# A change to a kernel

A Trainium2 kernel in raw Bass. Each change is traced through the code before it is run; then its result is given, and at the end why.

## The inputs

From the reference program:

~~~python
kernel_name = 'mk_xattn_seq_d4_seqx_r8_687a22'
~~~

The reference program's inputs, by name, type and shape:

~~~text
x: float32 [4, 256, 256]
ctx_2048: float32 [4, 64, 256]
mask_BxS2_ik0: int32 [4, 64]
mask_BxS2_bf1: bool [4, 64]
L0_xattn_q_w: float32 [256, 256]
L0_xattn_q_b: float32 [256]
L0_xattn_kv_w: float32 [256, 512]
L0_xattn_kv_b: float32 [512]
L0_xattn_out_w: float32 [256, 256]
L0_xattn_out_b: float32 [256]
L0_xattn_postnorm_w: float32 [256]
L0_xattn_mlp_w1: float32 [256, 1024]
L0_xattn_mlp_b1: float32 [1024]
L0_xattn_mlp_w2: float32 [1024, 256]
L0_xattn_mlp_b2: float32 [256]
L1_xattn_ln1_scale: float32 [256]
L1_xattn_ln1_offset: float32 [256]
L1_xattn_wq1: float32 [256, 2048]
L1_xattn_bq1: float32 [2048]
L1_xattn_wk1: float32 [256, 2048]
L1_xattn_bk1: float32 [2048]
L1_xattn_wv1: float32 [256, 2048]
L1_xattn_bv1: float32 [2048]
L1_xattn_wo1: float32 [2048, 256]
L1_xattn_bo1: float32 [256]
L1_xattn_bias_k1: float32 [1, 1, 16, 128]
L1_xattn_bias_v1: float32 [1, 1, 16, 128]
L1_xattn_ln2_scale: float32 [256]
L1_xattn_ln2_offset: float32 [256]
L1_xattn_wq2: float32 [256, 2048]
L1_xattn_bq2: float32 [2048]
L1_xattn_wk2: float32 [256, 2048]
L1_xattn_bk2: float32 [2048]
L1_xattn_wv2: float32 [256, 2048]
L1_xattn_bv2: float32 [2048]
L1_xattn_wo2: float32 [2048, 256]
L1_xattn_bo2: float32 [256]
L1_xattn_bias_k2: float32 [1, 1, 16, 128]
L1_xattn_bias_v2: float32 [1, 1, 16, 128]
L1_xattn_ln_mlp_scale: float32 [256]
L1_xattn_ln_mlp_offset: float32 [256]
L1_xattn_w_fc1: float32 [256, 1024]
L1_xattn_b_fc1: float32 [1024]
L1_xattn_w_fc2: float32 [1024, 256]
L1_xattn_b_fc2: float32 [256]
L2_xattn_ln1_w: float32 [256]
L2_xattn_ln1_b: float32 [256]
L2_xattn_q_w: float32 [256, 256]
L2_xattn_q_b: float32 [256]
L2_xattn_k_w: float32 [256, 256]
L2_xattn_k_b: float32 [256]
L2_xattn_v_w: float32 [256, 256]
L2_xattn_v_b: float32 [256]
L2_xattn_cproj_w: float32 [256, 256]
L2_xattn_cproj_b: float32 [256]
L2_xattn_ln2_w: float32 [256]
L2_xattn_ln2_b: float32 [256]
L2_xattn_fc_w: float32 [256, 1024]
L2_xattn_fc_b: float32 [1024]
L2_xattn_proj_w: float32 [1024, 256]
L2_xattn_proj_b: float32 [256]
L3_xattn_ln1_scale: float32 [256]
L3_xattn_ln1_offset: float32 [256]
L3_xattn_wq1: float32 [256, 2048]
L3_xattn_bq1: float32 [2048]
L3_xattn_wk1: float32 [256, 2048]
L3_xattn_bk1: float32 [2048]
L3_xattn_wv1: float32 [256, 2048]
L3_xattn_bv1: float32 [2048]
L3_xattn_wo1: float32 [2048, 256]
L3_xattn_bo1: float32 [256]
L3_xattn_bias_k1: float32 [1, 1, 16, 128]
L3_xattn_bias_v1: float32 [1, 1, 16, 128]
L3_xattn_ln2_scale: float32 [256]
L3_xattn_ln2_offset: float32 [256]
L3_xattn_wq2: float32 [256, 2048]
L3_xattn_bq2: float32 [2048]
L3_xattn_wk2: float32 [256, 2048]
L3_xattn_bk2: float32 [2048]
L3_xattn_wv2: float32 [256, 2048]
L3_xattn_bv2: float32 [2048]
L3_xattn_wo2: float32 [2048, 256]
L3_xattn_bo2: float32 [256]
L3_xattn_bias_k2: float32 [1, 1, 16, 128]
L3_xattn_bias_v2: float32 [1, 1, 16, 128]
L3_xattn_ln_mlp_scale: float32 [256]
L3_xattn_ln_mlp_offset: float32 [256]
L3_xattn_w_fc1: float32 [256, 1024]
L3_xattn_b_fc1: float32 [1024]
L3_xattn_w_fc2: float32 [1024, 256]
L3_xattn_b_fc2: float32 [256]
~~~

## The kernel

This version passes the check below. Parts that the changes do not touch are left out, as marked.

~~~python
import numpy as np
from contextlib import ExitStack
import concourse.bass as bass
from concourse import mybir
F32 = mybir.dt.float32
F32R = mybir.dt.float32r
I32 = mybir.dt.int32
U8 = mybir.dt.uint8
ACT = mybir.ActivationFunctionType
ALU = mybir.AluOpType
AX = mybir.AxisListType
P = 128
D = 256
DH = D // P
B = 4
S = 256
C = 64
TOK = B * S
TILES = TOK // P
H = 16
PAIRS = H // 2
HD = 16
HK = 128
# ... lines 24 to 30 stand in the diff
WO = 3 * D + 1
VT0 = 5
ATTN = [("L1", 1), ("L1", 2), ("L3", 1), ("L3", 2)]
COLS = {}
def _col(name, n):
    COLS[name] = (sum(w for _, w in COLS.values()), n)
# ... lines 37 to 39 left out
for _l in ("L1", "L3"):
    _col(f"{_l}_ln_mlp_scale", DH)
    _col(f"{_l}_ln_mlp_offset", DH)
    _col(f"{_l}_b_fc1", FT)
_col("L0_q_b", DH)
_col("L0_k_b", DH)
_col("L0_v_b", DH)
_col("L0_postnorm_w", DH)
_col("L0_mlp_b1", FT)
_col("L2_ln1_w", DH)
# ... lines 50 to 56 stand in the diff
_col("zero", DH)
NCOLS = sum(w for _, w in COLS.values())
ROWS = ["L0_out_b", "L0_mlp_b2", "L1_b_fc2", "L2_cproj_b", "L2_proj_b", "L3_b_fc2"]
UPDATES = [("L0", TILES), ("M0", B), ("T0", TILES), ("T1", TILES), ("M1", B),
           ("L2", TILES), ("M2", B), ("T2", TILES), ("T3", TILES), ("M3", B)]
def rows_before(phase):
    n = 0
    for name, k in UPDATES:
        if name == phase:
            return n
        n += k
    return n
# ... lines 69 to 75 left out
def build(nc, t):
    ctx = ExitStack()
    with ctx:
        def sb(name, shape, dt=F32):
            return ctx.enter_context(nc.sbuf_tensor(name, shape, dt))
        def sem(name):
            return ctx.enter_context(nc.semaphore(name))
        x = sb("x", [P, TILES, D])
        ctxT = sb("ctxT", [P, 2, DH, B * C])
        cols = sb("cols", [P, NCOLS])
        brow = sb("brow", [P, len(ROWS), D])
# ... lines 87 to 92 stand in the diff
        mask_f = sb("mask_f", [P, B * C])
        mask0 = sb("mask0", [P, B * C], F32R)
        mask2 = sb("mask2", [1, B * C])
        def overlay(name, shape, dt):
            with nc.sbuf_tensor(name, shape, dt) as tile:
                return tile
        arena_r = overlay("arena_r", [P, 16384], F32R)
        arena = sb("arena", [P, 16384])
# ... lines 101 to 113 left out
        K0 = first_r[:, :].rearrange("p (m j n) -> p m j n", m=2, j=4)
        PN = H * C + H
        prob = sb("prob", [P, 2, PN])
        wq = sb("wq", [P, 2, 2, D], F32R)
# ... lines 118 to 132 stand in the diff
        wp2 = ring[:, 0:2, 0:4 * D]
        vw2 = ring[:, 2, 0:4 * D].rearrange("p (w d n) -> p w d n", w=2, d=DH)
        w1L = overlay("w1L", [P, DH, F], F32R)
        w1 = sb("w1", [P, DH, F])
        w2L = overlay("w2L", [P, FT, D], F32R)
        w2 = sb("w2", [P, FT, D])
# ... lines 139 to 153 left out
        pT = pT_all[:, 0:2 * 8 * P].rearrange("p (k c n) -> p k c n", k=2, c=8)
        early_slots = pT_all[:, :].rearrange("p (k n) -> p k n", k=4)
        def pT0(n):
# ... lines 157 to 159 left out
            if k == 4:
                return arena[:, 1024:1024 + VT0 * P]
            at = 2 * 4 * KEYS0 + (k - 5) * VT0 * P
            return late_slots[:, at:at + VT0 * P]
        mx = sb("mx", [P, 2, H])
        mx2 = sb("mx2", [P, 2, H])
        sm = sb("sm", [P, 2, H])
# ... lines 167 to 173 stand in the diff
        hidH = arena_r[:, 5632:9728].rearrange("p (k f n) -> p k f n", k=2, f=FT)
        ps = ctx.enter_context(nc.psum_tensor("ps", [P, 8, 512], F32))
        spare_k = nc.dram_tensor("spare_k", (B, 2, 2, P, KEYS0), F32).ap()
        spare_q = nc.dram_tensor("spare_q", (B, 2, 2, P, S), F32).ap()
# ... lines 178 to 188 left out
        pool_set = sem("pool_set")
# ... lines 190 to 193 left out
        proj_ps = sem("proj_ps")
# ... lines 195 to 232 left out
        z_ready = sem("z_ready")
        zT_ps = sem("zT_ps")
        h_ready = sem("h_ready")
        s_ps = sem("s_ps")
        s_used = sem("s_used")
# ... lines 238 to 242 left out
        e_ready = sem("e_ready")
        rinv_ready = sem("rinv_ready")
        p_ready = sem("p_ready")
        pT_ps = sem("pT_ps")
# ... lines 247 to 259 stand in the diff
        zm_ready = sem("zm_ready")
        zmT_ps = sem("zmT_ps")
        hm_ready = sem("hm_ready")
# ... lines 263 to 268 left out
        hid_ready = sem("hid_ready")
        f2_ps = sem("f2_ps")
        dve_step = sem("dve_step")
        def col(name, i=0, n=1):
            at = COLS[name][0] + i
            return cols[:, at:at + n]
        PASSES = ((0, 0), (0, 1), (1, 0))
# ... lines 276 to 286 stand in the diff
        JOBS = [("kc", m) for m in range(4)] + [("vc", b) for b in range(B)]
        NJ = len(JOBS)
        def step0(n):
            return n // 16, 4 * (n // 8 % 2) + n % 4, n // 4 % 2
        def base0_out(t):
            bank = 7 - t if t < 4 else 7
# ... lines 293 to 300 left out
        def _(sp):
# ... lines 302 to 306 left out
            sp.dma_start(bo[:, :, :], t["bo"]).then_inc(in_vec, 16)
            sp.dma_start(arena[:, 10752:11264].rearrange("p (d n) -> p d n", d=DH), t["vw0"]).then_inc(in_vw0, 16)
            def load_mlp(l):
                if l > 0:
                    sp.wait_ge(rows_done, rows_before(f"M{l - 1}") + B)
# ... lines 312 to 323 left out
            def spread0(b, m):
# ... lines 325 to 342 left out
                for block, part in enumerate((0, 0, 1)):
                    for e in range(2):
                        at = 32 * block + 16 * e
# ... lines 346 to 351 left out
            sp.wait_ge(pool_set, 1)
            sp.dma_start(first_q[96:97, :].bitcast(F32).rearrange("p (k n) -> p k n", n=P),
                         ones[96:97, :].unsqueeze(1).broadcast_to([1, 32, P])).then_inc(row_set, 16)
# ... lines 355 to 365 left out
            sp.wait_ge(s0_ps, TILES * PAIRS)
# ... lines 367 to 372 left out
            sp.dma_start(vw2, t["vw2"]).then_inc(in_l2, 16)
            sp.wait_ge(rows_done, rows_before("M1"))
            sp.dma_start(ctxD, t["ctxD"]).then_inc(in_l2, 16)
            load_mlp(2)
            sp.wait_ge(rows_done, rows_before("M2"))
# ... lines 378 to 380 left out
            for b in range(B):
                sp.wait_ge(rows_done, rows_before("M3") + b + 1)
# ... lines 383 to 385 left out
        def _(pool):
            g = nc.gpsimd
            g.memset(ones[:, :], 1.0).then_inc(pool_set, 1)
# ... lines 389 to 400 stand in the diff
                g.tensor_tensor(dst[:, n, :], x[:, n, :], brow[:, ROWS.index(name), :], ALU.add).then_inc(xb_ready, 1)
            pool.wait_ge(in_vec, 64)
            def keys(a, heads):
                scale, shift = lnb[:, a % 2, 0, 0:D], lnb[:, a % 2, 1, 0:D]
                for h in heads:
                    n = a * H + h
                    k = n % 2
                    if h == 0:
                        pool.wait_ge(in_ln, 16 * (a + 1))
                        g.tensor_tensor(shift, shift, scale, ALU.subtract).then_inc(g_ready, 1)
# ... lines 411 to 413 left out
                    g.tensor_tensor(u[:, k, :], ring[:, n % RING, 512:768], scale, ALU.mult).then_inc(u_ready, 1)
# ... lines 415 to 419 left out
                    else:
                        pool.wait_ge(vacc_ready, n)
                        g.tensor_tensor(vacc[:, :], vacc[:, :], vpart[:, k, :], ALU.add).then_inc(vacc_ready, 1)
            def split_weights(l, j):
# ... lines 424 to 435 left out
                else:
                    pool.wait_ge(w_step, 8 * l + c + 1)
                    g.tensor_tensor(wL, w, wH.bitcast(F32), ALU.subtract).then_inc(w_split, 1)
# ... lines 439 to 459 left out
            def tokens(a):
                for n in range(TILES):
# ... lines 462 to 466 left out
                    pool.wait_ge(z_ready, SEQ[a] * TILES + n + 1)
                    g.tensor_tensor(x[:, n, :], x[:, n, :], crow[:, :], ALU.add).then_inc(xb_ready, 1)
                    pool.wait_ge(rinv_ready, 8 * a + n + 1)
                    pm = prob[:, k, 0:HALF].rearrange("p (h c) -> p h c", c=C)
# ... lines 471 to 477 left out
            def mlp_rows(l, name):
                for b in range(B):
# ... lines 480 to 485 left out
                    for pair in range(FT // 2):
                        two = slice(2 * pair, 2 * pair + 2)
                        pool.wait_ge(hid_ready, (l * B + b) * FT + 2 * pair + 2)
                        g.tensor_tensor(hidL[:, (b + 1) % 2, two, :], hid[:, (b + 1) % 2, two, :], hidH[:, b % 2, two, :].bitcast(F32),
# ... lines 490 to 501 stand in the diff
            keys(0, range(2))
            power("T0", 2, 1)
            keys(0, range(2, H))
# ... lines 505 to 513 left out
            for n in range(TILES):
                if n + 2 < TILES:
                    power("L2", n + 2, 1)
                pool.wait_ge(z_ready, 2 * TILES + n + 1)
# ... lines 518 to 536 left out
        def _(pe):
            mm = nc.tensor.matmul
            def project():
                for n, (kind, i) in enumerate(JOBS):
# ... lines 541 to 543 left out
                    if kind == "kc":
                        for d in range(DH):
                            mm(o[:, 0:B * C], wp2[:, d, 512 + i * P:512 + (i + 1) * P], ctxT[:, 0, d, :],
                               start=(d == 0), stop=False)
# ... lines 548 to 555 stand in the diff
                if b >= 1:
                    pe.wait_ge(hm_ready, n)
                for d in range(DH):
                    for u in range(2):
                        at = d * 256 + u * P
                        last = nc.tensor.transpose(ps[:, turn_bank(l, b), at:at + P],
                                                   z[:, k, u, d * P:(d + 1) * P], ident[:, :])
                last.then_inc(zmT_ps, 1)
            def up(l, b, fs):
                n, k = l * B + b, b % 2
                if fs[0] == 0:
                    pe.wait_ge(hs_ready, n + 1)
                    if b == 0:
                        pe.wait_ge(w_split, 8 * l + 4)
                for f in fs:
                    if b >= 1 and f % 2 == 0:
                        pe.wait_ge(hid_ready, (n - 1) * FT + f + 2)
                    block = slice(f * P, (f + 1) * P)
                    o = up_slot(l, b, f)
                    for d in range(DH):
                        mm(o, w1H[:, d, block], hH[:, k, d, :], start=(d == 0), stop=False)
                        mm(o, w1H[:, d, block], hL[:, k, d, :], start=False, stop=False)
                        last = mm(o, w1L[:, d, block], hH[:, k, d, :], start=False, stop=(d == 1))
                    last.then_inc(f1_ps, 1)
                    if f == FT // 2 - 1 and 1 <= b < B - 1:
                        turn_m(l, b + 1)
            def down(l, b):
# ... lines 583 to 585 left out
                else:
                    pe.wait_ge(rows_done, rows_before(f"M{l}") + b)
                for u in range(2):
                    at = slice(u * P, (u + 1) * P)
                    for f in range(FT):
                        if u == 0 and f % 2 == 0:
                            pe.wait_ge(hidL_ready, (n * FT + f) // 2 + 1)
# ... lines 593 to 597 left out
            def attend0():
# ... lines 599 to 607 left out
                def values_of(b, j):
                    o = v0_out(b, j)
                    if j < 2:
                        for v in range(2):
                            for d in range(DH):
                                at = C * j + v * P
# ... lines 614 to 646 left out
                def values(n):
                    pe.wait_ge(pt0_ready, n + 4)
                    if n % 16 == 0:
                        pe.wait_ge(v0_ready, 3 * (n // 16) + 3)
                    if n % 8 == 0 and n > 0:
                        pe.wait_ge(o0_ready, n // 8)
                    for c in range(VT0):
                        for i in range(n, n + 4):
                            b, r, u = step0(i)
                            at = slice(32 * (r % 4), 32 * (r % 4) + 32)
                            last = mm(ps[at, 6, u * P:(u + 1) * P], V0[:, b, c, r, :], pT0(i)[:, c * P:(c + 1) * P],
                                      start=(c == 0), stop=(c == VT0 - 1))
                    last.then_inc(pv0_ps, 1)
                def output(g):
                    if g == 0:
                        pe.wait_ge(in_w0, 16 * 4)
                    pe.wait_ge(o0_ready, 2 * (g // 2 + 1))
                    bank = 6 if g == TILES - 2 else 7
                    for d in range(DH):
                        last = mm(ps[:, bank, 256:512], oT0[:, g // 2 % 2, g % 2, d, :], ow0[:, d, :],
                                  start=(d == 0), stop=(d == 1))
                    last.then_inc(o_ps, 1)
                def aside(step, b):
# ... lines 670 to 682 left out
                    elif step == 6 and b >= 1:
                        pe.wait_ge(rows_done, 2 * (b - 1) + 1)
                        output(2 * (b - 1) + 1)
                    elif step == 8 and more:
                        if b >= 1:
                            pe.wait_ge(rows_done, 2 * b)
# ... lines 689 to 741 left out
            def turn_z(tile, n):
                k, at = tile % 2, 256 if tile == 1 else 0
                pe.wait_ge(z_ready, n + 1)
                if n >= 1 and tile != 1:
                    pe.wait_ge(h_ready, n)
# ... lines 747 to 749 left out
                last.then_inc(zT_ps, 1)
            def keys(a, seq):
                l, i = ATTN[a]
                def products(h):
# ... lines 754 to 765 left out
                    if h == 0:
                        pe.wait_ge(rows_done, rows_before(f"T{a}"))
# ... lines 768 to 781 left out
            def tokens(a, seq):
                base = seq * TILES
                pe.wait_ge(a_act, H * (a + 1))
                def constant_row():
                    pe.wait_ge(vacc_ready, H * (a + 1))
                    mm(ps[:, 6, 0:D], ones[:, :], vacc[:, :], start=True, stop=False)
                    mm(ps[:, 6, 0:D], ones[0:1, :], bo[:, a, :], start=False, stop=True).then_inc(crow_ps, 1)
                def scores(g):
                    n, k, b = base + g, g % 2, g // 2
                    pe.wait_ge(h_ready, n + 1)
# ... lines 792 to 794 left out
                    elif g >= 2:
                        pe.wait_ge(s_used, n - 1)
                    sl = slice(2 * (b % 2), 2 * (b % 2) + 2)
                    for half in range(2):
# ... lines 799 to 803 left out
                        last.then_inc(s_half if half == 0 else s_ps, 1)
# ... lines 805 to 814 left out
                def output(g):
                    n, k, b = base + g, g % 2, g // 2
                    pe.wait_ge(pT_act, n + 1)
                    if g == 0:
                        pe.wait_ge(crow_ready, a + 1)
                    else:
                        pe.wait_ge(rows_done, rows_before(f"T{a}") + g)
                    for c in range(PAIRS):
                        last = mm(ps[:, 6, 0:D], pT[:, k, c, :], VW[:, b, c, :], start=(c == 0), stop=(c == PAIRS - 1))
                    last.then_inc(o_ps, 1)
# ... lines 825 to 828 left out
                for i in range(1, TILES + 1):
# ... lines 830 to 833 left out
                    if i + 1 < TILES:
                        if a % 2 == 1 and i == TILES - 2:
                            pe.wait_ge(h_ready, base + TILES)
                            turn_m(a, 0)
                        scores(i + 1)
                    elif a % 2 == 1:
                        if i == TILES - 1:
                            turn_m(a, 1)
                            pe.wait_ge(s_used, base + TILES - 1)
                            up(a, 0, range(0, 4))
                        else:
                            pe.wait_ge(s_used, base + TILES)
                            up(a, 0, range(4, FT))
                    else:
                        if i == TILES - 1:
                            pe.wait_ge(s_used, base + TILES - 1)
# ... lines 850 to 854 left out
            def attend2(seq):
                base = seq * TILES
                pe.wait_ge(rows_done, rows_before("L2"))
# ... lines 858 to 861 left out
                def queries(g):
                    pe.wait_ge(h_ready, base + g + 1)
                    if g >= 1:
                        pe.wait_ge(q_ready, g)
                    for m in range(4):
                        for d in range(DH):
                            last = mm(ps[:, 4, m * P:(m + 1) * P], wp2[:, d, m * P:(m + 1) * P], hT[:, g % 2, d, 0:P],
                                      start=(d == 0), stop=(d == 1))
                    last.then_inc(q_ps, 1)
# ... lines 871 to 878 stand in the diff
                    pe.wait_ge(e_ready, n + 1)
                    pe.wait_ge(pT_act, n)
                    for c in range(PAIRS):
                        last = nc.tensor.transpose(ps[:, 5 + c // 4, (c % 4) * P:(c % 4 + 1) * P],
                                                   prob[:, k, c * P:(c + 1) * P], ident[:, :])
                    last.then_inc(pT_ps, 1)
# ... lines 885 to 947 stand in the diff
                    if i == 1 and l == 2:
                        up(l, i, range(0, 6))
                        pe.wait_ge(rows_done, rows_before(f"M{l}"))
                        up(l, i, range(6, FT))
                    elif i < B:
                        up(l, i, range(FT))
                    elif l % 2 == 0:
                        pe.wait_ge(hid_ready, (base + B - 1) * FT + 4)
                        heads_kv(l, 0)
                        heads_kv(l, 1)
                    if i == 1:
                        pe.wait_ge(rows_done, rows_before(f"M{l}"))
# ... lines 960 to 975 left out
        def job_out(eng, copy, n):
            kind, i = JOBS[n]
            o = ps[:, n % 7, :]
            if kind == "kc":
# ... lines 980 to 986 stand in the diff
            copy(VC[0:C, i, :, 0, 0:HD], ov[0:C, :, 0, :], None)
            return copy(VC[C:P, i, :, 1, 0:HD], ov[C:P, :, 1, :], None)
        @block.scalar
        def _(act):
            a_ = nc.scalar.activation
            def copy(out, in_, bias):
                if bias is None:
                    return a_(out, in_, ACT.Copy)
                return a_(out, in_, ACT.Identity, bias=bias)
            act.wait_ge(pool_set, 1)
            a_(mx2[:, 0, 0:1], ones[:, 0:1], ACT.Exp)
            act.wait_ge(in_vec, 64)
            def base0(t):
                m, w = t // 2 % 2, t % 2
                b, at = t // 4, slice(KEYS0, KEYS0 + S) if w else slice(0, KEYS0)
# ... lines 1002 to 1006 left out
                a_(HL[:, m, 0, at], base0_out(t), ACT.Identity,
                   bias=qb0[:, m:m + 1] if w else col("L0_k_b", m)).then_inc(base_copied, 1)
# ... lines 1009 to 1018 left out
            def exp0(n):
# ... lines 1020 to 1024 left out
                for e in range(2):
                    last = a_(prob0[:, n % 4, e * KEYS0:(e + 1) * KEYS0], ps[:, 2 * (n % 2) + e, 0:KEYS0], ACT.Exp,
                              bias=nb[:, n % 2, e:e + 1], scale=-1.0, accum_out=sm[:, n % 2, e:e + 1])
                last.then_inc(p0_ready, 1)
            def values0(half):
                b, d = half // 2, half % 2
                act.wait_ge(pv0_ps, 2 * (half + 1))
                if b >= 2 and d == 0:
# ... lines 1033 to 1044 stand in the diff
                   ("L3_ln_mlp_scale", "L3_ln_mlp_offset", "L3_b_fc1", ACT.Gelu))
            def turned_m(l, b):
                n, k = l * B + b, b % 2
                scale, offset, _, _ = MLP[l]
                act.wait_ge(zmT_ps, n + 1)
                for dst in (hT, hH):
                    for d in range(DH):
                        last = a_(dst[:, k, d, :], ps[:, turn_bank(l, b), d * 256:(d + 1) * 256], ACT.Identity,
                                  scale=col(scale, d), bias=col(offset, d))
                last.then_inc(hm_ready, 1)
            def gelus(l, b, fs):
                n = l * B + b
                _, _, bias, gelu = MLP[l]
                for f in fs:
                    if f % 2 == 0:
                        act.wait_ge(f1_ps, n * FT + f + 2)
                    a_(hidH[:, b % 2, f, :], up_slot(l, b, f), gelu, bias=col(bias, f))
                    a_(hid[:, (b + 1) % 2, f, :], up_slot(l, b, f), gelu, bias=col(bias, f)).then_inc(hid_ready, 1)
# ... lines 1063 to 1091 left out
            def plus_one(n):
                at = 256 if n % TILES == 1 else 0
                act.wait_ge(zT_ps, n + (2 if n % TILES == 0 else 1))
                a_(hT[:, n % 2, :, 0:P], ps[:, 7, at:at + D].rearrange("p (d n) -> p d n", d=DH), ACT.Identity,
                   bias=ones[:, 0:1]).then_inc(h_ready, 1)
            def scaled(n, scale, offset, bank=7):
                k = n % 2
                act.wait_ge(zT_ps, n + 1)
# ... lines 1100 to 1102 left out
                last.then_inc(h_ready, 1)
# ... lines 1104 to 1108 left out
            def keys(a, seq):
# ... lines 1110 to 1112 left out
                for step in range(H + 1):
                    n = a * H + step
                    k = n % 2
                    if step < H:
# ... lines 1117 to 1119 left out
                        a_(KT[:, k, 0, :], ps[:, k, 0:B * C], ACT.Identity, bias=kvd[:, 0, n:n + 1]).then_inc(k_ready, 1)
                        if n >= 2:
                            act.wait_ge(vw_ps, n - 1)
                        a_(VT[:, k, :], ps[:, k, 256:512], ACT.Identity, bias=kvd[:, 1, n:n + 1]).then_inc(v_ready, 1)
# ... lines 1124 to 1140 left out
            def tokens(a, seq):
# ... lines 1142 to 1150 left out
                for g in range(TILES):
                    n, k = base + g, g % 2
                    act.wait_ge(sub_half, 8 * a + g + 1)
                    a_(prob[:, k, 0:HALF], prob[:, k, 0:HALF], ACT.Exp, scale=-scale).then_inc(e_half, 1)
                    act.wait_ge(s_used, n + 1)
                    a_(prob[:, k, HALF:H * C], prob[:, k, HALF:H * C], ACT.Exp, scale=-scale)
                    act.wait_ge(mx2_ready, 8 * a + g + 1)
                    a_(prob[:, k, H * C:PN], mx2[:, k, :], ACT.Exp, scale=-scale).then_inc(e_ready, 1)
# ... lines 1159 to 1162 left out
                    if a % 2 == 1 and g == TILES - 2:
                        turned_m(a, 0)
                if a % 2 == 1:
                    turned_m(a, 1)
                    gelus(a, 0, range(0, 4))
                turned_p(TILES - 1)
                if a % 2 == 1:
# ... lines 1170 to 1183 stand in the diff
                            last = a_(pT[:, k, 4 * half:4 * half + 4, :],
                                      ps[:, 5 + half, :].rearrange("p (c n) -> p c n", c=4), ACT.Copy)
                        last.then_inc(pT_act, 1)
                    if i < TILES:
                        n, k = base + i, i % 2
# ... lines 1189 to 1205 stand in the diff
            tokens(0, 0)
            keys(1, 1)
            tokens(1, 1)
            mlp(1)
# ... lines 1210 to 1217 left out
        def _(dve):
            v = nc.vector
            steps = [0]
            def link(ins):
                steps[0] += 1
                ins.then_inc(dve_step, 1)
                dve.wait_ge(dve_step, steps[0])
            def copy(out, in_, bias):
                if bias is None:
                    return v.tensor_copy(out, in_)
                return v.tensor_scalar(out, in_, bias, None, ALU.add)
            v.memset(Q0[0:96, :, :, :, :].bitcast(F32), 0.0).then_inc(q0_set, 1)
            dve.wait_ge(in_base, 32)
            v.tensor_scalar(w0[:, 1, :, :], w0[:, 1, :, :], -1.0 / HD, None, ALU.mult).then_inc(w0_scaled, 1)
            dve.wait_ge(in_vec, 64)
            v.tensor_scalar(qb0[:, :], col("L0_q_b", 0, DH), -1.0 / HD, None, ALU.mult).then_inc(w0_scaled, 1)
            at_k, at_bias = COLS["L1_bk1"][0], COLS["L1_bias_k1"][0]
            v.tensor_tensor(kvd[:, :, :].rearrange("p w n -> p (w n)"), cols[:, at_k:at_k + 8 * H],
                            cols[:, at_bias:at_bias + 8 * H], ALU.subtract).then_inc(kvd_ready, 1)
# ... lines 1237 to 1239 left out
            v.tensor_scalar(mask2[:, :], mask2[:, :], 0.0, MASKED, ALU.is_equal, ALU.mult).then_inc(mask_ready, 1)
            def split0(t):
                m, w = t // 2 % 2, t % 2
                at = slice(KEYS0, KEYS0 + S) if w else slice(0, KEYS0)
                dve.wait_ge(base_copied, t + 1)
                v.scalar_tensor_tensor(HL[:, m, 1, at], base0_out(t),
                                       qb0[:, m:m + 1] if w else col("L0_k_b", m), HL[:, m, 0, at].bitcast(F32),
                                       ALU.add, ALU.subtract).then_inc(hl_ready, 1)
# ... lines 1248 to 1260 left out
            def invert0(n):
# ... lines 1262 to 1265 left out
                v.reciprocal(rinv[:, k, 0:2], sm[:, k, 0:2]).then_inc(rinv0_ready, 1)
            def rows0(g):
                dve.wait_ge(o_ps, g + 1)
                dve.wait_ge(xb_ready, g + 1)
                bank = 6 if g == TILES - 2 else 7
                v.tensor_tensor(x0[:, g, :], ps[:, bank, 256:512], x0[:, g, :], ALU.add).then_inc(rows_done, 1)
# ... lines 1272 to 1287 left out
            def mlp_z(l, b):
# ... lines 1289 to 1292 left out
                elif l >= 1:
                    dve.wait_ge(zT_ps, (1, 2, 4)[l - 1] * TILES + TILES - 1 + b)
# ... lines 1295 to 1303 left out
            for i in range(N + 3):
# ... lines 1305 to 1315 left out
                if i == 50:
                    dve.wait_ge(rows_done, 2)
                    mlp_spread(0, 0)
                elif i == 52:
                    dve.wait_ge(rows_done, 4)
# ... lines 1321 to 1325 left out
            def weights(a, h):
# ... lines 1327 to 1338 left out
                v.scalar_tensor_tensor(wq[:, k, 1, :], u[:, k, :], rho[:, k:k + 1], wq[:, k, 0, :].bitcast(F32),
                                       ALU.add, ALU.subtract).then_inc(wq_ready, 1)
            def keys_rest(a, h):
                n = a * H + h
                dve.wait_ge(v_ready, n + 1)
                v.scalar_tensor_tensor(KT[:, n % 2, 1, :], ps[:, n % 2, 0:B * C], kvd[:, 0, n:n + 1],
                                       KT[:, n % 2, 0, :].bitcast(F32), ALU.add, ALU.subtract).then_inc(k_rest, 1)
            def mlp(l):
                base = l * B
                def add(b):
                    dve.wait_ge(f2_ps, base + b + 1)
                    dve.wait_ge(xb_ready, TILES * XB_AT[f"M{l}"] + 2 * b + 2)
                    v.tensor_tensor(x[:, 2 * b:2 * b + 2, :], ps[:, 5:7, 0:D], x[:, 2 * b:2 * b + 2, :], ALU.add)\
                        .then_inc(rows_done, 1)
                mlp_split(l, 1)
                for b in range(B):
                    if b == 0:
                        dve.wait_ge(rows_done, rows_before(f"M{l}"))
# ... lines 1357 to 1363 left out
                if l == 1:
                    dve.wait_ge(zmT_ps, base + B)
                    dve.wait_ge(rows_done, rows_before("M1") + B // 2 + 1)
# ... lines 1367 to 1375 left out
                    tile_z("L2", 2 * TILES + g, g)
# ... lines 1377 to 1398 left out
            def tile_z(phase, n, g):
                k = g % 2
                if n >= 2:
                    dve.wait_ge(zT_ps, n - 1)
                dve.wait_ge(rstd_ready, norms_before(phase) + g + 1)
                normalise(z[:, k, 0, :], x[:, g, :], k, 0, False).then_inc(z_ready, 1)
            def tokens(a, seq):
                base = seq * TILES
                def softmax(g):
                    n, k = base + g, g % 2
                    main = [ps[:, SCORES[k][half], :].rearrange("p (h c) -> p h c", c=C) for half in range(2)]
                    pm = [prob[:, k, half * HALF:(half + 1) * HALF].rearrange("p (h c) -> p h c", c=C)
# ... lines 1411 to 1414 left out
                    for half in range(2):
                        if half == 0:
                            dve.wait_ge(s_half, 8 * a + g + 1)
                        else:
                            dve.wait_ge(s_ps, n + 1)
                        link(v.tensor_reduce(mx[:, k, part[half]], main[half], AX.X, ALU.max))
                        v.scalar_tensor_tensor(pm[half], of(mx, half), 0.0, main[half], ALU.max, ALU.subtract)\
                            .then_inc(sub_half if half == 0 else s_used, 1)
                    v.tensor_scalar(mx2[:, k, :], mx[:, k, :], 0.0, None, ALU.max).then_inc(mx2_ready, 1)
# ... lines 1424 to 1433 left out
                    v.reciprocal(rinv[:, k, :], sm[:, k, :]).then_inc(rinv_ready, 1)
                    dve.wait_ge(rinv_ready, 8 * a + g + 1)
                    v.tensor_tensor(pm[1], pm[1], of(rinv, 1), ALU.mult).then_inc(p_half, 1)
                def add(g):
                    dve.wait_ge(o_ps, TILES + base + g + 1)
                    dve.wait_ge(xb_ready, TILES * XB_AT[f"T{a}"] + g + 1)
                    v.tensor_tensor(x[:, g, :], ps[:, 6, 0:D], x[:, g, :], ALU.add).then_inc(rows_done, 1)
                for g in range(TILES):
# ... lines 1442 to 1445 left out
                    if a % 2 == 1 and g == TILES - 3:
                        dve.wait_ge(rows_done, rows_before(f"T{a}") + 2)
                        mlp_spread(a, 0)
                    elif a % 2 == 1 and g == TILES - 2:
                        mlp_z(a, 0)
                        dve.wait_ge(rows_done, rows_before(f"T{a}") + 4)
# ... lines 1452 to 1457 left out
                if a % 2 == 1:
                    add(TILES - 2)
                    add(TILES - 1)
                else:
                    first_tiles(a + 1, seq + 1, lambda: add(TILES - 2))
                    add(TILES - 1)
# ... lines 1464 to 1470 stand in the diff
                def queries(g):
                    dve.wait_ge(q_ps, g + 1)
                    v.tensor_tensor(qT2[:, g % 2, :, :], ps[:, 4, :].rearrange("p (m n) -> p m n", m=4),
# ... lines 1474 to 1510 stand in the diff
                        tile_z("L2", base + i + 3, i + 3)
                    if i == TILES - 3:
                        dve.wait_ge(rows_done, rows_before("L2") + 2)
                        mlp_spread(2, 0)
                    elif i == TILES - 2:
                        mlp_z(2, 0)
                        dve.wait_ge(rows_done, rows_before("L2") + 4)
# ... lines 1518 to 1536 left out
def _halves(w):
    return np.ascontiguousarray(np.asarray(w).reshape(-1, P, w.shape[-1]).transpose(1, 0, 2))
def _padded(w):
    out = np.zeros((w.shape[0], H, 32), w.dtype)
    out[:, :, :HD] = w.reshape(w.shape[0], H, HD)
    return out.reshape(w.shape[0], H * 32)
def _padded_bias(v, row16):
    out = np.zeros((H, 32), v.dtype)
# ... lines 1545 to 1550 stand in the diff
    kvw = i["L0_kv_w"].reshape(D, D, 2)
    kvb = i["L0_kv_b"].reshape(D, 2)
    kin = np.concatenate([i["ctx_2048"], i["x"]], axis=1)
    kinT = _halves(np.ascontiguousarray(kin.reshape(B * KEYS0, D).T)).reshape(P, DH, B, KEYS0)
    cT = np.ascontiguousarray(i["ctx_2048"].reshape(B * C, D).T)
    cTs = np.ascontiguousarray(cT.reshape(D, 2, 2, C)[:, :, ::-1].reshape(D, B * C))
    cD = np.repeat(cT.reshape(D, B, 1, C), 2, axis=2).reshape(D, B * 2 * C)
    cols = np.zeros((P, NCOLS), f)
    for name, (at, n) in COLS.items():
# ... lines 1560 to 1574 left out
    for a, (l, k) in enumerate(ATTN):
# ... lines 1576 to 1580 left out
        heads[a] = np.concatenate([wk, wv, wqT, bq, wo], axis=2)
    return {
        "ctxT": np.stack([_halves(cT), _halves(cTs)], axis=1),
        "ctxD": _halves(cD).reshape(P, DH, B, 2 * C),
        "kinT": kinT,
        "x": np.ascontiguousarray(i["x"].reshape(TILES, P, D).transpose(1, 0, 2)),
# ... lines 1587 to 1598 stand in the diff
        "lnb": np.stack([np.stack([i[f"{l}_ln{k}_scale"], i[f"{l}_ln{k}_offset"]]) for l, k in ATTN]),
        "heads": heads,
    }
# ... lines 1602 to 1618 left out
~~~

## The check

Each version is built for the chip and then run in the instruction-level simulator with its race detector on. The run must end, and the outputs must be finite and agree with the reference within bounds. A version can fail by a data race, a semaphore race, a deadlock, NaN or inf, wrong values, a read of memory that it has not written, or a refusal by the build. The simulator fills memory that was never written with NaN and refuses most reads of bytes that still belong to an earlier tile.

## Change 1, to the kernel above

~~~diff
--- before.py
+++ after.py
@@ -24,7 +24,6 @@
 F = 1024
 FT = F // P
 KEYS0 = S + C
-VO = HD + 1
 MASKED = -1.0e30
 WIDTH = 4 * D + 1
 RING = 4
@@ -50,7 +49,6 @@
 _col("L2_ln1_b", DH)
 _col("L2_q_b", 4)
 _col("L2_k_b", 4)
-_col("L2_v_b", DH)
 _col("L2_ln2_w", DH)
 _col("L2_ln2_b", DH)
 _col("L2_fc_b", FT)
@@ -87,6 +85,7 @@
         ident = sb("ident", [P, P])
         ones = sb("ones", [P, P])
         e16q = sb("e16q", [1, P])
+        sums_of = sb("sums_of", [P, 2 * HD])
         qb0 = sb("qb0", [P, DH])
         mask_i = sb("mask_i", [P, B * C], I32)
         mask_u = sb("mask_u", [1, B * C], U8)
@@ -118,15 +117,15 @@
         VT = sb("VT", [P, 2, B * C])
         u = sb("u", [P, 2, D])
         vpart = sb("vpart", [P, 2, D])
-        KC = arena[:, 9728:13824].rearrange("p (m b n) -> p m b n", m=4, b=B)
-        VC = arena[:, 13824:14912].rearrange("p (b r e c) -> p b r e c", b=B, r=PAIRS, e=2)
+        KC = arena[:, 9728:11776].rearrange("p (m b n) -> p m b n", m=4, b=B)
+        VC = arena[:, 11776:12800].rearrange("p (b r e c) -> p b r e c", b=B, r=PAIRS, e=2)
         ctxD = arena[:, 14912:15936].rearrange("p (d b n) -> p d b n", d=DH, b=B)
         lnb = sb("lnb", [P, 2, 2, D + 1])
         kvd = sb("kvd", [P, 2, 4 * H])
         rho = sb("rho", [P, 2])
         vacc = sb("vacc", [P, D])
         crow = sb("crow", [P, D])
-        bo = sb("bo", [1, 4, D])
+        bo = sb("bo", [1, 5, D])
         first_q = overlay("first_q", [P, 2 * 4 * 2 * S], F32R)
         Q0 = first_q[:, :].rearrange("p (m j e n) -> p m j e n", m=2, j=4, e=2)
         ring = sb("ring", [P, RING, WIDTH])
@@ -167,7 +166,7 @@
         rinv = sb("rinv", [P, 2, H])
         nb = sb("nb", [P, 2, 2])
         qT2 = arena[:, 4096:5120].rearrange("p (k m n) -> p k m n", k=2, m=4)
-        on = arena[:, 5120:5632].rearrange("p (k n) -> p k n", k=2)
+        inv2 = arena[:, 5120:5376]
         oT = sb("oT", [P, 2, DH, P])
         hid = arena[:, 0:4096].rearrange("p (k f n) -> p k f n", k=2, f=FT)
         hidL = arena_r[:, 0:4096].rearrange("p (k f n) -> p k f n", k=2, f=FT)
@@ -247,13 +246,10 @@
         pT_act = sem("pT_act")
         o_ps = sem("o_ps")
         rows_done = sem("rows_done")
-        kc_step = sem("kc_step")
         kc_clear = sem("kc_clear")
         q_ps = sem("q_ps")
         q_ready = sem("q_ready")
         pv_ps = sem("pv_ps")
-        on_ready = sem("on_ready")
-        oT_ps = sem("oT_ps")
         oT_ready = sem("oT_ready")
         var_ready = sem("var_ready")
         rstd_ready = sem("rstd_ready")
@@ -276,11 +272,11 @@
         HALF = H // 2 * C
         def up_slot(l, b, f):
             if b == 0 and l > 0:
-                bank, half = (((2, 4, 5, 6) if l == 2 else (0, 1, 2, 5))[f // 2], f % 2)
+                bank, half = (((0, 4, 5, 6) if l == 2 else (0, 1, 2, 5))[f // 2], f % 2)
             else:
                 bank, half = f // 2, f % 2
             return ps[:, bank, half * 256:(half + 1) * 256]
-        TURN_M = ((7, 7), (7, 7), (4, 2), (7, 7))
+        TURN_M = ((7, 7), (7, 7), (4, 7), (7, 7))
         SCORES = ((0, 1), (2, 5))
         def turn_bank(l, b):
             return TURN_M[l][b] if b < 2 else 4
@@ -389,12 +385,16 @@
             g.memset(V0, 0.0).then_inc(pool_set, 1)
             g.memset(ident[:, :], 0.0).then_inc(pool_set, 1)
             g.memset(e16q[:, :], 0.0).then_inc(pool_set, 1)
-            pool.wait_ge(pool_set, 4)
+            g.memset(sums_of[:, :], 0.0).then_inc(pool_set, 1)
+            pool.wait_ge(pool_set, 5)
             g.affine_select(out=ident[:, :], in_=ident[:, :], compare_op=ALU.not_equal, fill=1.0,
                             base=0, pattern=[[-1, P]], channel_multiplier=1).then_inc(pool_set, 1)
             g.memset(e16q[:, :].rearrange("p (q r) -> p q r", q=4)[:, :, HD:HD + 1], 1.0).then_inc(pool_set, 1)
             g.memset(lnb[:, :, 1, D:D + 1], 1.0).then_inc(pool_set, 1)
-            pool.wait_ge(pool_set, 7)
+            g.memset(sums_of[0:C, 0:HD], 1.0).then_inc(pool_set, 1)
+            pool.wait_ge(pool_set, 9)
+            g.memset(sums_of[C:P, HD:2 * HD], 1.0).then_inc(pool_set, 1)
+            pool.wait_ge(pool_set, 10)
             g.memset(neg_half[:, :], -0.5).then_inc(consts_ready, 1)
             pool.wait_ge(consts_ready, 1)
             def add_row(dst, n, name):
@@ -490,12 +490,7 @@
                                         ALU.subtract).then_inc(hidL_ready, 1)
                     if l == 1 and b == 1:
                         pool.wait_ge(rows_done, rows_before("M1"))
-                        g.memset(arena[:, 9728:14912], 0.0).then_inc(kc_step, 1)
-                        pool.wait_ge(kc_step, 1)
-                        g.memset(VC[0:C, :, :, 0, HD:VO], 1.0).then_inc(kc_clear, 1)
-                        pool.wait_ge(kc_clear, 1)
-                        g.memset(VC[C:P, :, :, 1, HD:VO], 1.0).then_inc(kc_clear, 1)
-                        pool.wait_ge(kc_clear, 2)
+                        g.memset(arena[:, 9728:12800], 0.0).then_inc(kc_clear, 1)
             pool.wait_ge(xb_ready, TILES)
             mlp_rows(0, "L0_mlp_b2")
             first_norms(0)
@@ -548,8 +543,8 @@
                         mm(o[:, 0:B * C], e16q[:, :], mask2[:, :], start=False, stop=True).then_inc(proj_ps, 1)
                     else:
                         for d in range(DH):
-                            m = mm(o[:, 0:D], ctxD[:, d, i, :], vw2[:, 0, d, :], start=(d == 0), stop=(d == 1))
-                        m.then_inc(proj_ps, 1)
+                            mm(o[:, 0:D], ctxD[:, d, i, :], vw2[:, 0, d, :], start=(d == 0), stop=False)
+                        mm(o[:, 0:D], ones[0:1, :], bo[:, 4, :], start=False, stop=True).then_inc(proj_ps, 1)
             def turn_m(l, b):
                 n, k = l * B + b, b % 2
                 pe.wait_ge(zm_ready, n + 1)
@@ -871,8 +866,12 @@
                 def scores(g):
                     k, b = g % 2, g // 2
                     pe.wait_ge(q_ready, g + 1)
+                    if g >= 1:
+                        pe.wait_ge(s_used, base + g)
                     for m in range(4):
-                        last = mm(ps[:, m, 0:4 * C], qT2[:, k, m, :], KC[:, m, b, :], start=True, stop=True)
+                        for s in range(2):
+                            at = slice(C * s, C * s + C)
+                            last = mm(ps[:, s, m * P:(m + 1) * P], qT2[at, k, m, :], KC[at, m, b, :], start=True, stop=True)
                     last.then_inc(s_ps, 1)
                 def turn_p(g):
                     n, k = base + g, g % 2
@@ -885,63 +884,57 @@
                 def values(g):
                     n, k, b = base + g, g % 2, g // 2
                     pe.wait_ge(pT_act, n + 1)
-                    for r in range(PAIRS):
-                        at = 256 + r % 4 * 2 * VO
-                        last = mm(ps[:, r // 4, at:at + 2 * VO], pT[:, k, r, :],
-                                  VC[:, b, r, :, :].rearrange("p e c -> p (e c)"), start=True, stop=True)
+                    if g >= 1:
+                        pe.wait_ge(oT_ready, g)
+                    for s in range(2):
+                        for w in range(2):
+                            for m in range(4):
+                                c = 4 * s + m
+                                at = slice(32 * m, 32 * m + 32)
+                                what = VC[:, b, c, :, :].rearrange("p e c -> p (e c)") if w == 0 else sums_of[:, :]
+                                last = mm(ps[at, 2, w * D + s * P:w * D + (s + 1) * P], what, pT[:, k, c, :],
+                                          start=True, stop=True)
                     last.then_inc(pv_ps, 1)
                 def output(g):
                     pe.wait_ge(oT_ready, g + 1)
+                    if g >= 1:
+                        pe.wait_ge(rows_done, rows_before("L2") + g)
                     for d in range(DH):
-                        last = mm(ps[:, 3, 256:512], oT[:, g % 2, d, :], vw2[:, 1, d, :], start=(d == 0), stop=(d == 1))
+                        last = mm(ps[:, 3, 0:D], oT[:, g % 2, d, :], vw2[:, 1, d, :], start=(d == 0), stop=(d == 1))
                     last.then_inc(o_ps, 1)
-                def turns(gz, go):
-                    if 1 <= gz <= TILES:
-                        pe.wait_ge(h_ready, base + gz)
-                    if 1 <= go <= TILES:
-                        pe.wait_ge(oT_ready, go)
-                    if 0 <= go < TILES:
-                        pe.wait_ge(on_ready, go + 1)
-                        for d in range(DH):
-                            last = nc.tensor.transpose(ps[:, 7, 256 + d * P:256 + (d + 1) * P],
-                                                       on[:, go % 2, d * P:(d + 1) * P], ident[:, :])
-                        last.then_inc(oT_ps, 1)
-                    if gz < TILES:
-                        pe.wait_ge(z_ready, base + gz + 1)
-                        for d in range(DH):
-                            last = nc.tensor.transpose(ps[:, 7, d * P:(d + 1) * P],
-                                                       z[:, gz % 2, 0, d * P:(d + 1) * P], ident[:, :])
-                        last.then_inc(zT_ps, 1)
-                turns(0, -1)
-                turns(1, -1)
+                def turn_z2(g):
+                    if g >= 1:
+                        pe.wait_ge(h_ready, base + g)
+                    pe.wait_ge(z_ready, base + g + 1)
+                    for d in range(DH):
+                        last = nc.tensor.transpose(ps[:, 7, d * P:(d + 1) * P],
+                                                   z[:, g % 2, 0, d * P:(d + 1) * P], ident[:, :])
+                    last.then_inc(zT_ps, 1)
+                turn_z2(0)
+                turn_z2(1)
                 queries(0)
-                for i in range(TILES + 3):
-                    if 1 <= i <= TILES:
-                        pe.wait_ge(s_used, base + i)
-                    if i >= 3:
-                        pe.wait_ge(on_ready, i - 2)
-                    if i >= 4:
-                        pe.wait_ge(rows_done, rows_before("L2") + i - 3)
-                    if 2 <= i < TILES + 2:
-                        values(i - 2)
-                    if i >= 3:
-                        output(i - 3)
+                for i in range(TILES + 2):
                     if i < TILES:
                         scores(i)
                     if 1 <= i <= TILES:
                         turn_p(i - 1)
                     if i + 1 < TILES:
                         queries(i + 1)
+                    if 2 <= i <= TILES:
+                        output(i - 2)
+                    if i + 2 < TILES:
+                        turn_z2(i + 2)
                     if i == TILES - 1:
                         turn_m(2, 0)
-                    elif i == TILES + 1:
-                        pe.wait_ge(hid_ready, 2 * B * FT + 2)
+                    elif i == TILES:
                         turn_m(2, 1)
+                        pe.wait_ge(s_used, base + TILES)
+                        up(2, 0, range(0, 4))
+                    if 1 <= i <= TILES:
+                        values(i - 1)
+                    if i == TILES + 1:
                         up(2, 0, range(4, FT))
-                    if i < TILES + 2:
-                        turns(i + 2, i - 2)
-                    if i == TILES:
-                        up(2, 0, range(0, 4))
+                        output(TILES - 1)
             def mlp(l):
                 base = l * B
                 for i in range(1, B + 1):
@@ -980,7 +973,7 @@
                 c = COLS["L2_k_b"][0] + i
                 for j in range(4):
                     at = slice(32 * j, 32 * j + 32)
-                    last = copy(KC[at, i, :, j * C:(j + 1) * C], o[at, 0:B * C].rearrange("p (b n) -> p b n", b=B),
+                    last = copy(KC[at, i, :, j % 2 * C:(j % 2 + 1) * C], o[at, 0:B * C].rearrange("p (b n) -> p b n", b=B),
                                 cols[at, c:c + 1])
                 return last
             ov = o[:, 0:D].rearrange("p (r e c) -> p r e c", r=PAIRS, e=2)
@@ -1033,12 +1026,6 @@
                     act.wait_ge(o_ps, 2 * (b - 1))
                 a_(oT0[:, b % 2, :, d, :], ps[:, 6, 0:2 * P].rearrange("p (u n) -> p u n", u=2), ACT.Identity,
                    bias=col("L0_v_b", d)).then_inc(o0_ready, 1)
-            def turned_o(n, bias, at):
-                k = n % 2
-                act.wait_ge(oT_ps, n + 1)
-                for d in range(DH):
-                    last = a_(oT[:, k, d, :], ps[:, 7, at + d * P:at + (d + 1) * P], ACT.Identity, bias=col(bias, d))
-                last.then_inc(oT_ready, 1)
             MLP = (("L0_postnorm_w", "zero", "L0_mlp_b1", ACT.Gelu_apprx_tanh),
                    ("L1_ln_mlp_scale", "L1_ln_mlp_offset", "L1_b_fc1", ACT.Gelu),
                    ("L2_ln2_w", "L2_ln2_b", "L2_fc_b", ACT.Gelu_apprx_tanh),
@@ -1170,14 +1157,14 @@
                     gelus(a, 0, range(4, FT))
             def attend2(seq):
                 base = seq * TILES
-                act.wait_ge(kc_clear, 2)
+                act.wait_ge(kc_clear, 1)
                 for n in range(0, NJ, 2):
                     act.wait_ge(proj_ps, n + 1)
                     job_out(act, copy, n).then_inc(proj_act, 1)
                 scaled(base, "L2_ln1_w", "L2_ln1_b")
                 scaled(base + 1, "L2_ln1_w", "L2_ln1_b")
-                for i in range(TILES + 2):
-                    if 1 <= i <= TILES:
+                for i in range(TILES + 1):
+                    if i >= 1:
                         n, k = base + i - 1, (i - 1) % 2
                         act.wait_ge(pT_ps, n + 1)
                         for half in range(2):
@@ -1189,17 +1176,13 @@
                         act.wait_ge(s_used, n + 1)
                         a_(prob[:, k, 0:H * C], prob[:, k, 0:H * C], ACT.Exp, scale=float(HD) ** -0.5)\
                             .then_inc(e_ready, 1)
-                    if i >= 2:
-                        if i + 2 < TILES:
-                            act.wait_ge(zT_ps, base + i + 3)
-                        turned_o(i - 2, "L2_v_b", 256)
                     if i + 2 < TILES:
                         scaled(base + i + 2, "L2_ln1_w", "L2_ln1_b")
                     if i == TILES - 1:
                         turned_m(2, 0)
                     elif i == TILES:
+                        turned_m(2, 1)
                         gelus(2, 0, range(0, 4))
-                        turned_m(2, 1)
                 gelus(2, 0, range(4, FT))
             mlp(0)
             keys(0, 0)
@@ -1464,7 +1447,7 @@
             def attend2(seq):
                 base = seq * TILES
                 dve.wait_ge(rows_done, rows_before("L2"))
-                dve.wait_ge(kc_clear, 2)
+                dve.wait_ge(kc_clear, 1)
                 for n in range(1, NJ, 2):
                     dve.wait_ge(proj_ps, n + 1)
                     job_out(dve, copy, n).then_inc(proj_dve, 1)
@@ -1474,37 +1457,33 @@
                                     col("L2_q_b", 0, 4).unsqueeze(2).broadcast_to([P, 4, P]), ALU.add)\
                         .then_inc(q_ready, 1)
                 def values(g):
-                    k = g % 2
                     dve.wait_ge(pv_ps, g + 1)
-                    o = ps[:, 0:2, 256:256 + PAIRS * VO].rearrange("p q (h c) -> p q h c", h=PAIRS)
-                    rk = rinv[:, k, :].rearrange("p (q h) -> p q h", q=2)
-                    link(v.reciprocal(rk, o[:, :, :, HD]))
-                    v.tensor_tensor(on[:, k, :].rearrange("p (q h c) -> p q h c", q=2, h=PAIRS), o[:, :, :, 0:HD],
-                                    rk.unsqueeze(3).broadcast_to([P, 2, PAIRS, HD]), ALU.mult).then_inc(on_ready, 1)
+                    link(v.reciprocal(inv2, ps[:, 2, D:2 * D]))
+                    v.tensor_tensor(oT[:, g % 2, :, :], ps[:, 2, 0:D].rearrange("p (d n) -> p d n", d=DH),
+                                    inv2.rearrange("p (d n) -> p d n", d=DH), ALU.mult).then_inc(oT_ready, 1)
                 tile_z("L2", base + 2, 2)
                 queries(0)
-                for i in range(TILES + 3):
-                    if i < TILES:
-                        dve.wait_ge(s_ps, base + i + 1)
-                    if 2 <= i < TILES + 2:
+                for i in range(TILES + 2):
+                    if i >= 2:
                         values(i - 2)
                     if i < TILES:
                         k = i % 2
-                        main = ps[:, 0:4, 0:4 * C].rearrange("p m (j c) -> p m j c", c=C)
-                        mj = mx[:, k, :].rearrange("p (m j) -> p m j", m=4)
-                        pm = prob[:, k, 0:H * C].rearrange("p (m j c) -> p m j c", m=4, j=4)
+                        dve.wait_ge(s_ps, base + i + 1)
+                        main = ps[:, 0:2, :].rearrange("p s (m c) -> p s m c", c=C)
+                        mj = mx[:, k, :].rearrange("p (s m) -> p s m", s=2)
+                        pm = prob[:, k, 0:H * C].rearrange("p (s m c) -> p s m c", s=2, c=C)
                         link(v.tensor_reduce(mj, main, AX.X, ALU.max))
-                        v.tensor_tensor(pm, main, mj.unsqueeze(3).broadcast_to([P, 4, 4, C]), ALU.subtract)\
+                        v.tensor_tensor(pm, main, mj.unsqueeze(3).broadcast_to([P, 2, H // 2, C]), ALU.subtract)\
                             .then_inc(s_used, 1)
                     if i == TILES:
                         mlp_split(2, 0)
-                    if i >= 3:
-                        g = i - 3
+                    if i + 1 < TILES:
+                        queries(i + 1)
+                    if i >= 2:
+                        g = i - 2
                         dve.wait_ge(o_ps, TILES + base + g + 1)
                         dve.wait_ge(xb_ready, TILES * XB_AT["L2"] + g + 1)
-                        v.tensor_tensor(x[:, g, :], ps[:, 3, 256:512], x[:, g, :], ALU.add).then_inc(rows_done, 1)
-                    if i + 1 < TILES:
-                        queries(i + 1)
+                        v.tensor_tensor(x[:, g, :], ps[:, 3, 0:D], x[:, g, :], ALU.add).then_inc(rows_done, 1)
                     if i + 4 < TILES:
                         tile_spread(i + 4)
                     if i + 3 < TILES:
@@ -1545,6 +1524,8 @@
     out[:, :HD] = v.reshape(H, HD)
     out[:, HD] = row16
     return out.reshape(4, P).T
+def _by_strip(v):
+    return v.reshape(4, 2, 2, HD, *v.shape[1:]).transpose(1, 0, 2, *range(3, 3 + v.ndim)).reshape(v.shape)
 def _layout(i):
     i = {k.replace("_xattn_", "_"): np.asarray(v) for k, v in i.items()}
     f = np.float32
@@ -1587,12 +1568,13 @@
         "cols": cols,
         "mask_i": i["mask_BxS2_ik0"].reshape(1, B * C),
         "mask_u": np.ascontiguousarray(i["mask_BxS2_bf1"]).view(np.uint8).reshape(1, B * C),
-        "bo": np.stack([i[f"{l}_bo{k}"] for l, k in ATTN])[None],
+        "bo": np.stack([i[f"{l}_bo{k}"] for l, k in ATTN] + [_by_strip(i["L2_v_b"])])[None],
         "w0": np.stack([_halves(np.ascontiguousarray(kvw[:, :, 0])), _halves(i["L0_q_w"])], axis=1),
         "vw0": _halves(np.ascontiguousarray(kvw[:, :, 1])),
         "ow0": _halves(i["L0_out_w"]),
         "wp2": _halves(np.concatenate([_padded(i["L2_q_w"]), _padded(i["L2_k_w"])], axis=1)),
-        "vw2": np.stack([_halves(i["L2_v_w"]), _halves(i["L2_cproj_w"])], axis=1),
+        "vw2": np.stack([_halves(np.ascontiguousarray(_by_strip(np.ascontiguousarray(i["L2_v_w"].T)).T)),
+                         _halves(_by_strip(i["L2_cproj_w"]))], axis=1),
         "brow": brow,
         "w1": np.stack([_halves(i[k]) for k in ("L0_mlp_w1", "L1_w_fc1", "L2_fc_w", "L3_w_fc1")]),
         "w2": np.stack([_halves(i[k]) for k in ("L0_mlp_w2", "L1_w_fc2", "L2_proj_w", "L3_w_fc2")]),
~~~

### Trace

**1. Inventory, in diff order.**
- `VO`, the `L2_v_b` column, `kc_step`, `on_ready`, `oT_ps`: deleted.
- `sums_of` [P,32] is new; `bo` gains a fifth row.
- `KC` shrinks to arena 9728:11776, `VC` to 11776:12800; `inv2` at 5120:5376 replaces `on`.
- `up_slot` for l=2, b=0: bank 2 becomes bank 0. `TURN_M[2][1]`: bank 2 becomes 7.
- Pool: three more `pool_set` increments; one clear of 9728:12800, `kc_clear` to 1.
- PE: v jobs add a bias row; scores in banks 0 and 1; values transposed into bank 2; output in bank 3, 0:256; `turn_z2`; new loop order.
- `job_out`: `j % 2` blocks.
- ACT: `turned_o` gone, `turned_m(2, 1)` before `gelus`.
- DVE: reciprocal into `inv2`, product into `oT`, loop shortened.
- Host: `_by_strip` on v bias, v weights, cproj weights.

**2. Pool counts.** ones, V0, ident, e16q and sums_of give 5, matching `pool_set, 5`. Affine select, e16q, lnb and the first sums block give 9. The last block gives 10. Each overlapping rewrite of `sums_of` follows a wait. PE reads it only after `kc_clear` and the job copies, which Pool reaches after its own wait for 10. The printed waits elsewhere ask for 1; a left-out one with a larger number cannot be judged.

**3. Sizes.** KC is 4·4·128 = 2048 words and VC is 4·8·2·16 = 1024, so both fill their slices, and the memset covers 9728+2048+1024 = 12800. `ctxD` at 14912 is untouched. Growth in SBUF is 1024 + 128 bytes per partition; the total cannot be formed.

**4. Does the head order agree everywhere?** Head 4m+j sits in q strip j of chunk m. For s=0, rows 0:64 hold j=0,1, and KC places them at columns 0 and 64, zero elsewhere; s=1 holds j=2,3 likewise. Bank s, columns m·128+e·64, is head 4m+2s+e. `pm` keeps this order, so pT chunk 4s+m has head e on rows 64e. `_by_strip` reshapes heads to (m,s,e) and puts s first, so VC's r=4s+m holds the same heads. Its transpose axes are 1,0,2,3 for a vector and 1,0,2,3,4 for a matrix, both valid. The mask row 16 lies inside each strip and is copied with it.

**5. Values.** Stationary [128,32], moving [128,128], output partitions 32m, columns s·128. Partition 32m+16e+c of half s is row (s,m,e,c), exactly the reordered cproj row. `sums_of` has ones in rows 0:64, columns 0:16, and rows 64:128, columns 16:32, so columns 256:512 hold each head's sum on all 16 of its partitions. The v bias is added to every context row; the weights sum to one after division, so it survives unchanged. The `bo` row was loaded under `in_vec`, on which Pool waits before the vacc increments PE already needed in T0. Adding it as a one-row matmul closes the open group with `stop=True`.

**6. Hardware rules.** The two score row tiles write different banks. The value matmuls are column tiles of bank 2, which the Trainium skill's "PSUM — Partial Sum Buffer" permits in disjoint partitions; none accumulates, so cleared bits do no harm. DVE's product has one PSUM input, as that page requires. The reciprocal output is linked before it is read.

**7. Bank reuse, first trips.** PE i=0: scores(0) after q_ready 1, queries(1), turn_z2(2). i=1: scores(1) waits `s_used` base+1, turn_p(0), queries(2), turn_z2(3), values(0) on pT_act base+1. i=2: output(0) on oT_ready 1, values(1) waits oT_ready 1 before overwriting bank 2. Output(1) waits one row done before bank 3. Bank 7 is guarded by `h_ready`, bank 4 by `q_ready`, banks 5 and 6 by `pT_act`. The waits between `project` and attend2 are left out, but the old scores already took banks 0 to 3 there.

**8. SBUF reuse.** Is single `inv2` overwritten early? DVE waits o_ps for g before values(g+1), and output(g) waited oT_ready g+1, which fires on the product reading `inv2`. Closed, and the same chain frees oT. prob[k] at trip i needs turn_p(i-2), issued at PE trip i-1 before scores(i); matmuls complete in order, so s_ps covers it. hT[k] is rewritten after zT of tile g+2, issued after queries(g). pT[k] is rewritten after turn_p(i-1), issued after values(i-3). qT2[k] is rewritten after queries(g), behind scores(g-2).

**9. Deadlock, middle trip i=4.** PE scores(4) needs q_ready 5, given at DVE i=3. DVE values(2) needs PE values(2) from i=3. DVE then takes scores(4), queries(5), and add(2), and PE issues those in that order with output(2) next. PE's output(2) needs oT_ready 3, given at the top of DVE i=4, and add(1), done at DVE i=3. turn_z2(6) needs tile_z(6), also from DVE i=3. ACT exp(4) needs s_used. No cycle.

**10. Last trips.** i=7: turn_m(2,0) takes bank 4 after scores(7) waited q_ready 8. values(6) follows it; zm_ready for b=0 comes from DVE i=6. i=8: turn_p(7), output(6), turn_m(2,1). Bank 7 is free: hm_ready 9 follows ACT's scaled tile 7. ACT now runs turned_m(2,1) before gelus, as PE orders them. up(2,0,0:4) writes bank 0 after s_used base+8, bank 4 after the split's hs_ready; DVE's mlp_split(2,0) needs only hm_ready and values(6). values(7) follows.

**11. Where does DVE call mlp_z(2,1)?** It must come no later than the tail of trip 8, because DVE trip 9 waits for values(7), which PE issues after turn_m(2,1). The call stands in the left-out lines. The printed branches prepare block 1 at trip 6, and its required rows are present then. No printed line shows a cycle.

**12. Into the MLP.** PE i=9 writes banks 5 and 6 after values(7) waited pT_act base+8. output(7) waits oT_ready 8, so DVE's last bank 2 read is over before up(2,1) f=4 writes it. Bank 3 for f=6 waits `rows_done` M2. Bank 0 for f=0 waits hid_ready of the first pair. The removed `hid_ready` wait guarded bank 2, no longer shared with turn_m.

**13. Weighing.** The riskiest new access is bank 2, shared by values and later up(2,1); `pe.wait_ge(oT_ready, g)` and output(7)'s wait close it. The residual risks are the hidden mlp_z placement, hidden `pool_set` waits, and space. The forecast is a pass.

Verdict before the run: it passes the check (chance of passing: 83 in 100).

### Result

The version passed the check. It also gave the right result on a Trainium2 chip.

## Why change 1 passed

A near version failed with a data race:

~~~text
RaceCondition: Serialization hazard (Pool instruction with Q7 core 4 writing SBUF partitions 64-79 then Pool instruction with Q7 core 0 writing SBUF partitions 64-79): the earlier instruction is Pool instruction #13 and engine Pool is only synchronized with Pool instructions through #9 when the current instruction issues; two Q7 cores both reading, or both writing, the same 16 SBUF partitions at the same time can corrupt data and hang the Pool engine (seen on trn2 hardware). Make the Pool engine wait for the earlier instruction's completion before it issues the current one.
Earlier instruction:
[cut]
~~~

From that version to this one:

~~~diff
--- before.py
+++ after.py
@@ -393,4 +393,5 @@
             g.memset(lnb[:, :, 1, D:D + 1], 1.0).then_inc(pool_set, 1)
             g.memset(sums_of[0:C, 0:HD], 1.0).then_inc(pool_set, 1)
+            pool.wait_ge(pool_set, 9)
             g.memset(sums_of[C:P, HD:2 * HD], 1.0).then_inc(pool_set, 1)
             pool.wait_ge(pool_set, 10)
~~~

The change is safe at the place exposed by the near version: Pool's set-up memsets. `g.memset(sums_of[C:P, HD:2 * HD], 1.0)` starts at partition 64, so its Q7 core 0 writes partitions 64-79. Instructions starting at partition 0 and spanning 128 partitions, such as the `ident` affine select and `g.memset(lnb[:, :, 1, D:D + 1], 1.0)`, write partitions 64-79 with core 4.

Both stand after the wait for 5, so that wait does not cover them. The added `pool.wait_ge(pool_set, 9)` counts all nine earlier increments, so both are complete before the core map shifts. `pool.wait_ge(pool_set, 10)` then guards the return to partition 0 at `neg_half`.

Without the 9 wait, the message reports Pool instruction #13, core 4, against core 0 on 64-79, with Pool synchronized only through #9. It does not name the tile. The earlier instruction is likely the `lnb` memset or the affine select. It cannot be `sums_of[0:C, 0:HD]`, which ends at partition 63, and the full `sums_of` clear is already covered by the wait for 5.

The deciding rule, two cores on the same 16 partitions even for different bytes, comes from the message. The Trainium skill's "GPSIMD Engine Reference" adds that consecutive Pool instructions are no barrier between cores.

The trace in hindsight. The forecast was right, but the trace missed the reason for the critical wait. Step 2 counted 5, 9 and 10 correctly, yet tested only "Each overlapping rewrite of `sums_of`"; it never considered that different tiles on the same partitions collide when the start partition moves to 64.

Step 3 is false in "Growth in SBUF is 1024 + 128 bytes": removing `_col("L2_v_b", DH)` takes back 8, so the net growth of these tensors is 1144 bytes per partition.

Step 10's "needs only hm_ready and values(6)" and step 11's placement of `mlp_z(2, 1)` rested on left-out lines. The pass settles deadlock, space and build doubts for this version. The bank 2 chain of steps 7 and 12 stands in printed lines.

To carry over. When a Pool instruction is added with a different start partition, recompute which Q7 core serves each 16 partitions and check that Pool waits for every earlier Pool instruction in which a different core serves those partitions and both instructions read them or both write them, whatever the tile, and again before the start moves back.
